# A change to a kernel

A Trainium2 kernel in raw Bass. Each change is traced through the code before it is run; then its result is given, and at the end why.

## The inputs

From the reference program:

~~~python
kernel_name = 'mk_prb_d1_jaxref_r4_a5c8c1'
~~~

The reference program's inputs, by name, type and shape:

~~~text
L0_attn_x: float32 [8, 1024, 256]
L0_attn_Wq: float32 [256, 1024]
L0_attn_bq: float32 [1024]
L0_attn_Wkv: float32 [256, 256]
L0_attn_bkv: float32 [256]
L0_attn_Wo: float32 [1024, 256]
L0_ffn_W_r: float32 [256, 256]
L0_ffn_W_k: float32 [256, 256]
L0_ffn_W_v: float32 [256, 256]
L0_ffn_mu_r: float32 [256]
L0_ffn_mu_k: float32 [256]
~~~

## The kernel

This version passes the check below. Parts that the changes do not touch are left out, as marked.

~~~python
import concourse.bass as bass
from concourse import mybir
from contextlib import ExitStack
B, T, E = 8, 1024, 256
H, D = 8, 128
P = 128
CT = E // P
CHUNK = 256
TPC = CHUNK // P
NC = T // CHUNK
NT = T // P
PAIRS = H // 2
SUB = P // H
STEPS = NT * H
SCALE = float(D) ** -0.5
EPS = 1e-5
MASKED = 1e30
HUGE = 3e38
# ... lines 19 to 28 stand in the diff
SHARED = NT // 2 * H
TURNS = (
    ((0, "FK", 0, 0),
     (1, "XT", 1, 0),
     (4, "Q", 1, 0),
     (6, "Q", 1, 1),
     (10, "FR", 0, 0),
     (10, "Q", 1, 2),
# ... lines 37 to 83 left out
def fillers():
    at = {it: [] for it in range(LAST_IT)}
    for r in range(NT):
        at[WO_AT[r]].append(("WO", r // TPC, r % TPC))
    for c in range(NC):
        for i, kind, ahead, p in TURNS[c]:
            at[c * PER + i].append((kind, c + ahead, p))
    return at
FILL = fillers()
# ... lines 93 to 104 stand in the diff
    for half in range(j, j + n):
        back = 1
        while not halves_of((s - back) % STEPS)[0] <= half < sum(halves_of((s - back) % STEPS)):
            back += 1
        if turned((s - back) % STEPS):
# ... lines 110 to 116 stand in the diff
for k, u in enumerate([u for it in range(SHARED) for u in FILL[it]]):
    G_BANK[u] = (k + 1) % 3
def turns():
    for it in range(LEAD):
        yield 0, it
    for b in range(B - 1):
        for it in range(LEAD, STEPS):
            yield b, it
        for it in range(LEAD):
            yield b, STEPS + it
            yield b + 1, it
    for it in range(LEAD, LAST_IT):
# ... lines 129 to 132 left out
def early(kind):
    return [1] if AT[kind][0] < 0 else []
def absent(b, c):
    return c == NC and b == B - 1
# ... lines 137 to 139 left out
def users_before():
    order = [(None, u) for u in START]
    for b, it in turns():
# ... lines 143 to 147 left out
    last, before = {}, {}
    for b, u in order:
        if u[0] == "S":
            bank = u[1] % 2 + 1
        elif u[0] == "T":
            bank = 3 + (T_FIRST[u[1]] + u[2]) % 2
        else:
            bank = G_BANK.get(u, 0)
        before[b, u] = last.get(bank)
        last[bank] = b, u
# ... lines 158 to 168 stand in the diff
    F, R = mybir.dt.float32, mybir.dt.float32r
    ALU, ACT = mybir.AluOpType, mybir.ActivationFunctionType
    x_v = x_d.rearrange("b (c t p) e -> (b c) p t e", t=TPC, p=P)
    out_v = out_d.rearrange("b (n p) e -> (b n) p e", p=P)
    with ExitStack() as ctx:
        def sb(name, shape, dt=F):
            return ctx.enter_context(nc.sbuf_tensor(name, shape, dt))
        def pb(name, shape):
            return ctx.enter_context(nc.psum_tensor(name, shape, F))
        def sem(name):
            return ctx.enter_context(nc.semaphore(name))
        xt = [sb(f"xt{i}", [P, CT, CHUNK], R) for i in range(2)]
# ... lines 181 to 187 stand in the diff
        wk = [sb(f"wk{i}", [P, CT, E], R) for i in range(2)]
        wkv = [sb(f"wkv{i}", [P, CT, 2 * D], R) for i in range(2)]
        wr = [sb(f"wr{i}", [P, CT, E], R) for i in range(2)]
        kh = [sb(f"kh{i}", [P, CT, CHUNK], R) for i in range(2)]
# ... lines 192 to 204 stand in the diff
        stats = sb("stats", [P, TPC, 6])
        mv = sb("mv", [P, TPC, 2])
        rstd = sb("rstd", [P, TPC])
# ... lines 208 to 210 left out
        qtmp = sb("qtmp", [P, QTMP, 2, CHUNK])
        mix = sb("mix", [P, CT, CHUNK])
        ka = sb("ka", [P, CT, CHUNK])
        gate = sb("gate", [P, TPC, E])
        xn = sb("xn", [P, TPC, E])
        X = sb("X", [P, 10, T // 2])
        bias = sb("bias", [P, 10])
# ... lines 218 to 225 stand in the diff
        pG = pb("pG", [P, 512])
        x_loaded = [sem(f"x_loaded{c}") for c in range(NC)]
        mu_loaded = sem("mu_loaded")
# ... lines 229 to 239 left out
        filled = {k: sem(f"filled_{k}") for k in ("XT", "KV", "KT", "Q", "FK", "FR", "FV", "WO")}
# ... lines 241 to 247 left out
        xt_ready = sem("xt_ready")
        kv_ready = sem("kv_ready")
        kt_hi = sem("kt_hi")
# ... lines 251 to 258 stand in the diff
        q_hi = sem("q_hi")
        q_ready = sem("q_ready")
        q_first = sem("q_first")
# ... lines 262 to 279 left out
        normed = sem("normed")
        turned_ready = sem("turned_ready")
        parked = [sem(f"parked{i}") for i in range(2)]
        landed = [sem(f"landed{i}") for i in range(4)]
        scaled = sem("scaled")
        turned_hi = sem("turned_hi")
        turned_lo = sem("turned_lo")
        t_filled = sem("t_filled")
        t_hi = sem("t_hi")
        t_lo = sem("t_lo")
        pv_done = sem("pv_done")
# ... lines 291 to 305 left out
        LATE = {2: ("wr", slice(0, CT)), 6: ("wv", slice(0, CT)),
                8: ("wo0", slice(0, 2)), 9: ("wo0", slice(2, 4)), 10: ("wo1", slice(0, 2)), 11: ("wo1", slice(2, 4))}
        def x_row(s, lo, hi):
            j, n = halves_of(s)
            return X[:, j:j + n, :].rearrange("p h n -> p (h n)")[:, lo:hi]
        def within_no(b, s):
# ... lines 312 to 319 stand in the diff
            k = G_BANK.get(u, 0)
            return pT[k - 3][:, :] if k > 2 else pS[k - 1][:, 1, :] if k else pG[:, :]
        block = ctx.enter_context(nc.Block())
        @block.sync
        def _(sp):
            sp.dma_start(xtok[:, 0, :, :], x_v[0, :, :, :]).then_inc(x_loaded[0], 16)
            def load(name, src):
                sp.dma_start(STAGE[name], src.rearrange("(t p) n -> p t n", p=P)).then_inc(w_loaded[name], 16)
# ... lines 328 to 330 left out
            sp.wait_ge(w_loaded["wq1"], 16)
            sp.dma_start(xtok[:, 1, :, :], x_v[1, :, :, :]).then_inc(x_loaded[1], 16)
            load("wr", wr_d)
            sp.dma_start(pet[:, CHUNK:T], pet_d[:, CHUNK:T]).then_inc(pet_loaded[1], 16)
            load("wv", wv_d)
            wo_v = wo_d.rearrange("(t p) n -> p t n", p=P)
            for i, name in enumerate(("wo0", "wo1")):
                sp.dma_start(STAGE[name], wo_v[:, i * H // 2:(i + 1) * H // 2, :]).then_inc(w_loaded[name], 16)
            for c in range(2, NC):
                sp.dma_start(xtok[:, c, :, :], x_v[c, :, :, :]).then_inc(x_loaded[c], 16)
            def store(b, c, t):
                sp.wait_ge(out_ready, b * NT + c * TPC + t + 1)
                sp.dma_start(out_v[b * NT + c * TPC + t, :, :], xtok[:, c, t, :]).then_inc(stored[c], 16)
            def reload(b, c):
# ... lines 345 to 382 stand in the diff
                    store(b, r // TPC, r % TPC)
                for r in [r for r in range(1, NT, TPC) if min(WO_AT[r] + 4, LAST_IT - 1) == it]:
                    if b < B - 1:
                        reload(b, r // TPC)
            for c in range(NC):
                sp.wait_ge(stored[c], 16 * TPC * B)
        @block.gpsimd
        def _(pool):
            nc.gpsimd.memset(ident[:, :], 0.0).then_inc(consts, 1)
            nc.gpsimd.memset(half[:, :], -0.5).then_inc(consts, 1)
            nc.gpsimd.memset(mask[:, :], 0.0).then_inc(consts, 1)
# ... lines 394 to 396 left out
            nc.gpsimd.memset(steps_of, MASKED).then_inc(tri_made, 1)
# ... lines 398 to 412 left out
            def split_xt(n):
                pool.wait_ge(xnt_ready, n + 1)
                nc.gpsimd.tensor_tensor(xt[1][:, :, :], xnt[:, :, 1:CHUNK + 1],
                                        xt[0][:, :, :].bitcast(F), ALU.subtract).then_inc(xt_ready, 1)
            def split_v(n, c):
                pool.wait_ge(v_hi, n + 1)
                tiles = slice(c * TPC, (c + 1) * TPC)
                nc.gpsimd.tensor_tensor(v[1][:, tiles, :], kv[:, 0, :].rearrange("p (t n) -> p t n", t=TPC), v[0][:, tiles, :].bitcast(F),
                                        ALU.subtract).then_inc(v_ready, 1)
            def split_q(n, slot, p, i, count=1):
                pool.wait_ge(q_hi, n * PAIRS + p + 1)
                h = 2 * p + i
# ... lines 425 to 454 stand in the diff
                if 0 <= s < STEPS:
                    w = width(s)
                    j = halves_of(s)[0]
                    pool.wait_ge(rec_ready, b * STEPS + s + 1)
                    pool.sem_inc(pool_passed, 1)
                    if packed(s):
                        own = (s % H + 1) * SUB
                        last = x_row(s, s // H * P, (s // H + 1) * P).rearrange("p (i n) -> p i n", i=4)
# ... lines 463 to 474 stand in the diff
                        continue
                    if kind == "XT":
                        split_xt(chunk_no(b, c))
                c, i = it // PER, it % PER
                if it < STEPS:
# ... lines 480 to 483 left out
                    if i == AT["ka_out"][c]:
                        pool.wait_ge(ka_hi, b * NC + c + 1)
                        nc.gpsimd.tensor_tensor(kh[1][:, :, :], ka[:, :, :], kh[0][:, :, :].bitcast(F),
                                                ALU.subtract).then_inc(ka_split, 1)
# ... lines 488 to 507 left out
        def _(act):
# ... lines 509 to 516 left out
            def xt_out(b, c):
# ... lines 518 to 524 left out
                if c % NC:
                    nc.scalar.copy(xnt[:, :, 0:1], xnt[:, :, CHUNK:CHUNK + 1]).then_inc(last_kept, 1)
                high = nc.scalar.copy(xt[0][:, :, :], g)
                if b is None:
                    high.then_inc(xt_first, 1)
# ... lines 530 to 533 left out
                nc.scalar.copy(xnt[:, :, 1:CHUNK + 1], g).then_inc(xnt_ready, 1)
            def kt_out(b, c):
                act.wait_ge(kv_ready, 2 * chunk_no(b, c) + 1)
                k0 = (c % NC) * CHUNK
                nc.scalar.activation(kt[0][:, k0:k0 + CHUNK], kv[:, 0, :], ACT.Copy, scale=-1.0
                                     ).then_inc(kt_hi, 1)
            def v_out(b, c):
                act.wait_ge(v_turned, chunk_no(b, c) + 1)
                if chunk_no(b, c) >= NC:
# ... lines 543 to 548 stand in the diff
                               qtmp[:, p % QTMP, :, :].rearrange("p i (t q) -> p i t q", q=SUB)).then_inc(q_hi, 1)
            def mix_before(n, which):
                if which or n:
                    act.wait_ge(mix_split, 2 * n + which)
                for t in range(CT):
                    m = (1 - which) * CT + t
                    nc.scalar.activation(mix[:, t, :], xnt[:, t, 0:CHUNK], ACT.Copy,
                                         scale=omu[:, m:m + 1]).then_inc(prev_ready, 1)
            def mix_out(n, which):
                if which:
                    act.wait_ge(filled["FK"], n + 1)
                elif n:
                    act.wait_ge(filled["FR"], n)
# ... lines 562 to 582 stand in the diff
                        mix_before(chunk_no(b, c), 1)
                    if i == AT["mixr_out"][c]:
                        mix_out(chunk_no(b, c), 1)
                    if i == AT["ka_out"][c]:
                        act.wait_ge(square_ready, b * NC + c + 1)
                        nc.scalar.copy(kh[0][:, :, :], ka[:, :, :]).then_inc(ka_hi, 1)
                    if i == AT["mixk_prev"][c] and not absent(b, c + 1):
                        act.wait_ge(xnt_ready, chunk_no(b, c + 1) + 1)
# ... lines 591 to 595 left out
                elif it == STEPS + 8 and not absent(b, NC):
                    act.wait_ge(pv_done, (b + 1) * (STEPS // 2))
# ... lines 598 to 634 left out
                if 0 <= first < STEPS and first % 2 == 0:
                    pair = first // 2
# ... lines 637 to 643 left out
                if 0 <= s < STEPS:
# ... lines 645 to 647 left out
                    nc.scalar.activation(x_row(s, 0, w), x_row(s, 0, w), ACT.Exp, bias=bias[:, j:j + 1],
                                         scale=-1.0, accum_out=total[:, j:j + 1]).then_inc(exp_done, 1)
# ... lines 650 to 668 left out
        def _(dve):
            def norm_stats(n):
                slot = n % NC
# ... lines 672 to 682 left out
            def norm_apply(n):
# ... lines 684 to 686 left out
                for t in range(TPC):
                    nc.vector.scalar_tensor_tensor(xn[:, t, :], xtok[:, n % NC, t, :], mv[:, t, 0:1],
                                                   rstd[:, t:t + 1].broadcast_to((P, E)),
                                                   ALU.subtract, ALU.mult).then_inc(xn_ready, 1)
            def kv_out(b, c):
                n = chunk_no(b, c)
                dve.wait_ge(filled["KV"], chunk_no(b, c) + 1)
                g = g_bank("KV", c, 0)
                t0 = (c % NC) * CHUNK
                if n == 1:
# ... lines 697 to 702 stand in the diff
                nc.vector.tensor_scalar(kv[:, 1, :], g[:, CHUNK:2 * CHUNK], bkv[:, 1:2], 0.0, ALU.add, ALU.add
                                        ).then_inc(kv_ready, 1)
            def kt_out(b, c):
                dve.wait_ge(kt_hi, chunk_no(b, c) + 1)
                k0 = (c % NC) * CHUNK
                nc.vector.scalar_tensor_tensor(kt[1][:, k0:k0 + CHUNK], kv[:, 0, :], -1.0,
                                               kt[0][:, k0:k0 + CHUNK].bitcast(F), ALU.mult, ALU.subtract
                                               ).then_inc(kt_ready, 1)
                dve.wait_ge(filled["KT"], chunk_no(b, c) + 1)
                dve.wait_ge(kt_ready, chunk_no(b, c) + 1)
                nc.vector.tensor_copy(kv[:, 0, :], g_bank("KT", c, 0)[:, 0:CHUNK]).then_inc(v_turned, 1)
            def q_out(b, c, p):
                n = chunk_no(b, c)
                dve.wait_ge(filled["Q"], chunk_no(b, c) * PAIRS + p + 1)
                if n * PAIRS + p >= QTMP:
                    dve.wait_ge(q_ready, 2 * (n * PAIRS + p - QTMP + 1))
                    dve.wait_ge(q_first, min(n * PAIRS + p - QTMP + 1, PAIRS))
# ... lines 720 to 722 left out
                for i in range(2):
                    h = 2 * p + i
                    nc.vector.scalar_tensor_tensor(qtmp[:, p % QTMP, i, :],
                                                   g_bank("Q", c, p)[:, i * CHUNK:(i + 1) * CHUNK], bq[:, h:h + 1],
                                                   pet[:, t0:t0 + CHUNK], ALU.add, ALU.add).then_inc(q_sum, 1)
            def token_mix(n, which):
                n = 2 * n + which
                x_now = xnt[:, :, 1:CHUNK + 1]
                dve.wait_ge(prev_ready, n * CT + CT)
                for t in range(CT):
                    m = (1 - which) * CT + t
# ... lines 734 to 739 stand in the diff
                dve.wait_ge(w_hi[name], done)
                nc.vector.tensor_tensor(W[name][1][:, tiles, :], STAGE[name][:, tiles, :],
                                        W[name][0][:, tiles, :].bitcast(F), ALU.subtract).then_inc(w_lo[name], 1)
            def split_first(p):
                dve.wait_ge(q_hi, p + 1)
                nc.vector.tensor_tensor(qt[1][:, 0, :, 2 * p, :],
                                        qtmp[:, p % QTMP, 0, :].rearrange("p (t q) -> p t q", q=SUB),
                                        qt[0][:, 0, :, 2 * p, :].bitcast(F), ALU.subtract).then_inc(q_first, 1)
# ... lines 748 to 750 left out
            nc.vector.tensor_reduce(mask[:, T - SUB:T], steps_of.rearrange("p h c -> p c h"),
                                    mybir.AxisListType.X, ALU.max).then_inc(tri_ready, 1)
            dve.wait_ge(xt_first, 1)
            nc.vector.tensor_tensor(xt[1][:, :, :], g_bank("XT", 0, 0).rearrange("p (t n) -> p t n", t=CT),
                                    xt[0][:, :, :].bitcast(F), ALU.subtract).then_inc(xt_ready, 1)
# ... lines 756 to 776 left out
            def turn(b, it):
                s = it - 2
                if 0 <= s < STEPS:
                    j = halves_of(s)[0]
                    dve.wait_ge(exp_done, b * STEPS + s + 1)
                    nc.vector.reciprocal(rec[:, j:j + 1], total[:, j:j + 1]).then_inc(rec_ready, 1)
                s = it - V_LAG
                if s in TURNED:
                    nk = s // H + 1
                    k = turned_no(b, s)
                    dve.wait_ge(normed, b * N_BODY + N_FIRST[s + 1])
                    if scaled_by_act(s):
                        dve.wait_ge(scaled, b * C_FIRST[STEPS] + C_FIRST[s + 1])
                    if k >= 2:
                        dve.wait_ge(parked[k % 2], 16 * (k // 2))
                    nc.vector.transpose(Y[:, k % 2, :, 0:nk, :].rearrange("p a k c -> p k a c"),
# ... lines 793 to 818 stand in the diff
                    n = chunk_no(b, c)
                    if kind == "XT":
                        if c == NC:
# ... lines 822 to 828 left out
                    elif kind == "FV":
                        dve.wait_ge(tanh_ready, n + 1)
                        dve.wait_ge(filled["FV"], n + 1)
                        nc.vector.scalar_tensor_tensor(gate[:, :, :], gate[:, :, :], 1.0,
                                                       g_bank(kind, c, p).rearrange("p (t n) -> p t n", t=TPC),
                                                       ALU.add, ALU.mult).then_inc(gated_ready, 1)
                        dve.wait_ge(gated_ready, n + 1)
                        nc.vector.scalar_tensor_tensor(xtok[:, c, :, :], gate[:, :, :], 0.5, xtok[:, c, :, :],
                                                       ALU.mult, ALU.add).then_inc(mixed, 1)
# ... lines 838 to 854 left out
                if 0 <= first < STEPS and first % 2 == 0:
                    pair = first // 2
# ... lines 857 to 882 left out
            for b, it in turns():
                turn(b, it)
                if b == 0 and it in LATE:
                    name, tiles = LATE[it]
                    weight_lo(name, tiles, len([x for i, x in LATE.items() if i <= it and x[0] == name]))
        @block.tensor
        def _(pe):
            PASSES = ((0, 0), (0, 1), (1, 0))
            def product(out, terms, start=True, stop=True):
                n = len(terms) * len(PASSES)
                k = 0
                for a, m in terms:
                    for i, j in PASSES:
                        last = nc.tensor.matmul(out, a[i], m[j], start=start and k == 0, stop=stop and k == n - 1)
# ... lines 897 to 925 left out
            def fill(b, u):
# ... lines 927 to 931 left out
                if kind == "XT":
                    pe.wait_ge(xn_ready, n * TPC + TPC)
                    for ct in range(CT):
                        for t in range(TPC):
                            o = ct * CHUNK + t * P
                            last = nc.tensor.transpose(out[:, o:o + P], xn[:, t, ct * P:(ct + 1) * P], ident[:, :])
                elif kind == "KV":
                    pe.wait_ge(xt_ready, n + 1)
                    for i in range(2):
                        last = product(out[:, i * CHUNK:(i + 1) * CHUNK],
                                       [([w[:, ct, i * D:(i + 1) * D] for w in wkv],
                                         [x[:, ct, :] for x in xt]) for ct in range(CT)])
                elif kind == "KT":
                    pe.wait_ge(kv_ready, 2 * n + 2)
                    for t in range(TPC):
                        last = nc.tensor.transpose(out[:, t * P:(t + 1) * P], kv[:, 1, t * P:(t + 1) * P], ident[:, :])
                elif kind == "Q":
                    pe.wait_ge(xt_ready, n + 1)
                    for i in range(2):
                        h = 2 * p + i
                        last = product(out[:, i * CHUNK:(i + 1) * CHUNK],
                                       [([w[:, ct, h * D:(h + 1) * D] for w in wq],
                                         [x[:, ct, :] for x in xt]) for ct in range(CT)])
                elif kind == "FK":
                    pe.wait_ge(mix_split, (b * NC + c) * 2 + 1)
                    for j in range(CT):
                        last = product(out[:, j * CHUNK:(j + 1) * CHUNK],
                                       [([w[:, ct, j * P:(j + 1) * P] for w in wk],
                                         [m[:, ct, :] for m in mh]) for ct in range(CT)])
                elif kind == "FR":
                    pe.wait_ge(mix_split, (b * NC + c) * 2 + 2)
                    for t in range(TPC):
                        last = product(out[:, t * E:(t + 1) * E],
                                       [([m[:, ct, t * P:(t + 1) * P] for m in mh],
                                         [w[:, ct, :] for w in wr]) for ct in range(CT)])
                elif kind == "FV":
                    pe.wait_ge(ka_split, b * NC + c + 1)
                    for t in range(TPC):
                        last = product(out[:, t * E:(t + 1) * E],
                                       [([m[:, ct, t * P:(t + 1) * P] for m in kh],
                                         [w[:, ct, :] for w in wv]) for ct in range(CT)])
                elif kind == "WO":
                    pe.wait_ge(o_hi, (b * NT + c * TPC + p + 1) * PAIRS)
                    for i, j in PASSES:
                        if i:
                            pe.wait_ge(o_lo, (b * NT + c * TPC + p + 1) * PAIRS)
                        for h in range(H):
                            last = nc.tensor.matmul(out[:, 0:E], ot[i][:, h, :], wo[j][:, h, :],
                                                    start=(i, j, h) == (0, 0, 0), stop=i == 1 and h == H - 1)
                last.then_inc(filled[kind], 1)
            def turn(b, it):
                first_row = b == 0
                s = it - T_LAG
                if 0 <= s < STEPS and not turned(s):
                    pe.wait_ge(normed, b * N_BODY + N_FIRST[s + 1])
                    if scaled_by_act(s):
                        pe.wait_ge(scaled, b * C_FIRST[STEPS] + C_FIRST[s + 1])
                    for m, (k, nk) in enumerate(t_banks(s)):
                        u = T_FIRST[s] + m
                        if BEFORE[b, ("T", s, m)]:
                            wait_emptied(*BEFORE[b, ("T", s, m)])
                        for i in range(nk):
                            last = nc.tensor.transpose(pT[u % 2][:, i * P:(i + 1) * P],
                                                       x_row(s, (k + i) * P, (k + i + 1) * P), ident[:, :])
                        last.then_inc(t_filled, 1)
# ... lines 997 to 999 left out
                for u in FILL[it]:
                    if u[0] != "WO" and u != ("KT", NC, 0) and not absent(b, u[1]):
                        fill(b, u)
                part = it - PV_LAG
                if 0 <= part < STEPS:
# ... lines 1005 to 1012 stand in the diff
                            if pair % (PER // 2) == 0:
# ... lines 1014 to 1040 stand in the diff
                    qi = s // H
                    c = qi // TPC
                    w = width(s)
                    n = chunk_no(b, c)
                    if s % PER == 0:
                        pe.wait_ge(kt_ready, n + 1)
                        pe.wait_ge(q_ready, n * H + H)
                        if first_row and s == 0:
                            pe.wait_ge(q_first, PAIRS)
# ... lines 1050 to 1055 left out
                    for a in range(halves):
                        last = product(pS[s % 2][:, a, 0:wn],
# ... lines 1058 to 1095 left out
def kernel(L0_attn_x, L0_attn_Wq, L0_attn_bq, L0_attn_Wkv, L0_attn_bkv, L0_attn_Wo, L0_ffn_W_r, L0_ffn_W_k,
# ... lines 1097 to 1101 left out
    arrays = {
# ... lines 1103 to 1109 left out
        "bq": np.asarray(L0_attn_bq).reshape(H, D).T,
        "bkv": np.asarray(L0_attn_bkv).reshape(2, D).T,
        "mu": np.concatenate([np.asarray(L0_ffn_mu_r).reshape(CT, P), np.asarray(L0_ffn_mu_k).reshape(CT, P)]).T,
        "pet": pe.T,
    }
    arrays = {name: np.ascontiguousarray(a) for name, a in arrays.items()}
    nc = bacc.Bacc("TRN2", target_bir_lowering=False, num_devices=1, dynamic_dma_scratch_size=1024)
# ... lines 1117 to 1123 stand in the diff
~~~

## The check

Each version is built for the chip and then run in the instruction-level simulator with its race detector on. The run must end, and the outputs must be finite and agree with the reference within bounds. A version can fail by a data race, a semaphore race, a deadlock, NaN or inf, wrong values, a read of memory that it has not written, or a refusal by the build. The simulator fills memory that was never written with NaN and refuses most reads of bytes that still belong to an earlier tile.

## Change 1, to the kernel above

~~~diff
--- before.py
+++ after.py
@@ -19,10 +19,16 @@
 T_LAG = 6
 PV_LAG = 8
 V_LAG = 3
-H_LAG = (7, 7)
-L_LAG = (7, 8)
+F_LAG = (4, 4, 4, 4, 4, 4, 4, 4)
+H_LAG = (7, 7, 7, 7, 7, 7, 7, 7)
+L_LAG = ((7, 8), (7, 8), (7, 8), (7, 8), (7, 8), (7, 8), (7, 8), (7, 8))
+MODE = ("0000", "0000", "1111", "1111", "1111", "1111", "1111", "1111")
+SCALED = ()
+EARLY = (0, 0, 0, 0, 0, 0, 0, 0)
 C_LAG = 2
-QTMP = 4
+QTMP = 3
+ADDED = 4
+ADD_ROW = 4
 LEAD = 11
 PER = TPC * H
 LAST_IT = STEPS + LEAD
@@ -93,12 +99,18 @@
 START = [("XT", 0, 0), ("KV", 0, 0), ("Q", 0, 0), ("KT", 0, 0)] + [("Q", 0, p) for p in range(1, PAIRS)]
 def halves_of(s):
     return HALVES[s], 1 if s < SHARED else 2
+def turns_of(s):
+    return int(MODE[s // H][s % H // 2])
 def turned(s):
-    return s >= 16 and s % 2 == 0
+    return s % 2 < turns_of(s)
 def packed(s):
     return s >= H and s % H < 2
+def sign(s):
+    return -1.0 if turned(s) else 1.0
+def summed_by_dma(s):
+    return turned(s) and not packed(s) and s // H >= ADD_ROW
 def zeroed(s):
-    return P - (s % H + 1) * SUB
+    return (s + 1) % 2 * SUB
 def turned_before(s):
     j, n = halves_of(s)
     found = []
@@ -110,7 +122,7 @@
             found.append((TURNED.index((s - back) % STEPS), s < back))
     return found
 def scaled_by_act(s):
-    return not packed(s) and (s > 999)
+    return s in SCALED and not packed(s)
 def width(s):
     return s // H * P + (s % H + 1) * SUB
 G_BANK = dict(zip(START, (0, 1, 2, 3, 4, 0, 2)))
@@ -158,11 +170,13 @@
     return before
 T_FIRST = [sum(len(t_banks(r)) for r in range(s)) for s in range(STEPS + 1)]
 T_BODY = T_FIRST[STEPS]
-N_FIRST = [sum((SUB * 2 if packed(r) else P) > (r % H + 1) * SUB for r in range(s))
-           + sum((not scaled_by_act(r)) + packed(r) for r in range(s)) for s in range(STEPS + 1)]
+N_FIRST = [sum((r + 1) % 2 + (not scaled_by_act(r)) + packed(r) for r in range(s)) for s in range(STEPS + 1)]
 N_BODY = N_FIRST[STEPS]
 TURNED = [s for s in range(STEPS) if turned(s)]
-WITHIN = [s for s in TURNED if packed(s)]
+SUMMED = [s for s in TURNED if summed_by_dma(s)]
+OTHERS = [s for s in TURNED if not summed_by_dma(s)]
+FETCHED = [s for s in range(0, STEPS, 2) if turned(s)]
+WITHIN = [s for s in FETCHED if packed(s)]
 C_FIRST = [sum(1 for r in range(s) if scaled_by_act(r)) for s in range(STEPS + 1)]
 BEFORE = users_before()
 def build(nc, x_d, wq_d, wkv_d, wo_d, wr_d, wk_d, wv_d, bq_d, bkv_d, mu_d, pet_d, out_d, park_d):
@@ -181,7 +195,7 @@
         mh = [sb(f"mh{i}", [P, CT, CHUNK], R) for i in range(2)]
         wv = [sb(f"wv{i}", [P, CT, E], R) for i in range(2)]
         kt = [sb(f"kt{i}", [P, T], R) for i in range(2)]
-        pt = [sb(f"pt{i}", [P, 2, NT, 2 * P], R) for i in range(2)]
+        pt = [sb(f"pt{i}", [P, 2 + i, 2 * NT * P], R) for i in range(2)]
         wo = [sb(f"wo{i}", [P, H, E], R) for i in range(2)]
         gap = sb("gap", [P, 16])
         wq = [sb(f"wq{i}", [P, CT, H * D], R) for i in range(2)]
@@ -192,13 +206,14 @@
         qt = [sb(f"qt{i}", [P, 2, CHUNK // SUB, H, SUB], R) for i in range(2)]
         v = [sb(f"v{i}", [P, NT, D], R) for i in range(2)]
         vs = sb("vs", [P, TPC, D], R)
+        vn = sb("vn", [P, NT, D], R)
         ot = [sb(f"ot{i}", [P, H, P], R) for i in range(2)]
         bq = sb("bq", [P, H])
         mu = sb("mu", [P, 4])
         omu = sb("omu", [P, 4])
         bkv = sb("bkv", [P, 2])
         pet = sb("pet", [P, T])
-        mask = sb("mask", [P, T])
+        mask = sb("mask", [P, T], mybir.dt.bfloat16)
         ident = sb("ident", [P, P])
         xtok = sb("xtok", [P, NC, TPC, E])
         kv = sb("kv", [P, 2, CHUNK])
@@ -218,8 +233,7 @@
         total = sb("total", [P, 10])
         rec = sb("rec", [P, 10])
         Y = sb("Y", [P, 2, 4, NT, 32])
-        Z = sb("Z", [P, 2, 4, NT, 32])
-        steps_of = Z[:, 0, 0, 0:4, :].rearrange("p k c -> p (k c)").rearrange("p (h c) -> p h c", h=H)
+        steps_of = X[:, 9, 0:P].rearrange("p (h c) -> p h c", h=H)
         pS = [pb(f"pS{i}", [P, 2, 512]) for i in range(2)]
         pT = [pb(f"pT{i}", [P, 512]) for i in range(2)]
         pO = pb("pO", [P, 512])
@@ -251,8 +265,11 @@
         kt_ready = sem("kt_ready")
         v_turned = sem("v_turned")
         v_hi = sem("v_hi")
+        v_neg = sem("v_neg")
+        added = [sem(f"added{i}") for i in range(ADDED)]
         v_ready = sem("v_ready")
         vs_zero = sem("vs_zero")
+        x_zero = sem("x_zero")
         vs_loaded = sem("vs_loaded")
         within_lo = sem("within_lo")
         q_sum = sem("q_sum")
@@ -312,8 +329,17 @@
             return b * len(WITHIN) + WITHIN.index(s)
         def turned_no(b, s):
             return b * len(TURNED) + TURNED.index(s)
-        def pt_of(i, s):
-            return pt[i][:, s // 2 % 2, :, s % 2 * P:(s % 2 + 1) * P]
+        def fetched_no(b, s):
+            return b * len(FETCHED) + FETCHED.index(s - s % 2)
+        def added_no(b, s):
+            return b * len(SUMMED) + SUMMED.index(s)
+        def lo_no(b, s):
+            return b * len(OTHERS) + OTHERS.index(s)
+        def pair_no(b, s):
+            return b * (STEPS // 2) + s // 2
+        def pt_of(i, b, s):
+            nk = s // H + 1
+            return pt[i][:, pair_no(b, s) % (2 + i), 0:2 * nk * P].rearrange("p (t a k c) -> p t a k c", t=2, a=4, c=32)
         def chunk_no(b, c):
             return 0 if b is None else b * NC + c
         def g_bank(*u):
@@ -345,38 +371,42 @@
                 sp.wait_ge(stored[c], (b + 1) * (16 * TPC))
                 sp.dma_start(xtok[:, c, :, :], x_v[b * NC + NC + c, :, :, :]).then_inc(x_loaded[c], 16)
             def park(b, s):
-                k, nk = turned_no(b, s), s // H + 1
+                k, m, nk = turned_no(b, s), fetched_no(b, s), s // H + 1
+                t = s % 2
                 sp.wait_ge(turned_ready, k + 1)
-                if k >= 4:
-                    sp.wait_ge(landed[k % 4], 64 * (k // 4))
-                sp.dma_start(park_d[k % 4, :, :, 0:nk * 32],
+                if m >= 4:
+                    sp.wait_ge(landed[m % 4], 64 * (m // 4))
+                sp.dma_start(park_d[m % 4, t, :, :, 0:nk * 32],
                              Y[:, k % 2, :, 0:nk, :].rearrange("p a k c -> p a (k c)")).then_inc(parked[k % 2], 16)
             def fetch(b, s):
-                k, nk = turned_no(b, s), s // H + 1
-                sp.wait_ge(parked[k % 2], 16 * (k // 2 + 1))
-                if k >= 2:
-                    sp.wait_ge(turned_lo, k - 1)
-                    done = (k - 2) // len(TURNED), TURNED[(k - 2) % len(TURNED)]
-                    if done[1] in WITHIN:
-                        sp.wait_ge(within_lo, within_no(*done) + 1)
+                g, m, nk = pair_no(b, s), fetched_no(b, s), s // H + 1
+                tiles = turns_of(s)
+                for t in range(tiles):
+                    k = turned_no(b, s + t)
+                    sp.wait_ge(parked[k % 2], 16 * (k // 2 + 1))
+                if g >= 3:
+                    sp.wait_ge(pv_done, g - 2)
                 for q in range(4):
-                    sp.dma_start(Z[32 * q:32 * (q + 1), k % 2, :, 0:nk, :].rearrange("r a k c -> r a (k c)"),
-                                 park_d[k % 4, :, q, 0:nk * 32].rearrange("(a r) n -> r a n", a=4)
-                                 ).then_inc(landed[k % 4], 16)
+                    rows = pt[1][32 * q:32 * (q + 1), g % 3, 0:tiles * nk * P].bitcast(F)
+                    sp.dma_start(rows.rearrange("r (x n) -> r x n", n=nk * 32),
+                                 park_d[m % 4, 0:tiles, :, q, 0:nk * 32].rearrange("t (a r) n -> r (t a) n", a=4)
+                                 ).then_inc(landed[m % 4], 16)
             def stack(b, c):
                 n = b * NC + c
                 sp.wait_ge(v_ready, n + 1)
                 if n:
                     sp.wait_ge(pv_done, (n * TPC - 1) * PAIRS + 1)
                 tiles = slice(c * TPC, (c + 1) * TPC)
-                for q, i in enumerate((0, 0, 1)):
-                    sp.dma_start(vs[32 * q:32 * (q + 1), :, :].bitcast(F), v[i][0:32, tiles, :].bitcast(F)
+                sp.wait_ge(v_neg, n + 1)
+                for q, part in enumerate((v[0], vn, v[1])):
+                    sp.dma_start(vs[32 * q:32 * (q + 1), :, :].bitcast(F), part[0:32, tiles, :].bitcast(F)
                                  ).then_inc(vs_loaded, 16)
             for b, it in turns():
                 if it < STEPS and it % PER == (2 if it >= PER else 11):
                     stack(b, it // PER)
-                if it - V_LAG - 1 in TURNED:
-                    fetch(b, it - V_LAG - 1)
+                for s in FETCHED:
+                    if s + F_LAG[s // H] == it:
+                        fetch(b, s)
                 if it - V_LAG in TURNED:
                     park(b, it - V_LAG)
                 for r in [r for r in range(NT) if min(WO_AT[r] + 1, LAST_IT - 1) == it]:
@@ -425,30 +455,31 @@
                 nc.gpsimd.tensor_tensor(qt[1][:, slot, :, h, :],
                                         qtmp[:, p % QTMP, i, :].rearrange("p (t q) -> p t q", q=SUB),
                                         qt[0][:, slot, :, h, :].bitcast(F), ALU.subtract).then_inc(q_ready, count)
+            def split_both(n, slot, p):
+                pool.wait_ge(q_hi, n * PAIRS + p + 1)
+                nc.gpsimd.tensor_tensor(qt[1][:, slot, :, 2 * p:2 * p + 2, :].rearrange("p t i q -> p i t q"),
+                                        qtmp[:, p % QTMP, :, :].rearrange("p i (t q) -> p i t q", q=SUB),
+                                        qt[0][:, slot, :, 2 * p:2 * p + 2, :].bitcast(F).rearrange("p t i q -> p i t q"),
+                                        ALU.subtract).then_inc(q_ready, 2)
             def split_mix(n, which):
                 pool.wait_ge(mix_hi, 2 * n + which + 1)
                 nc.gpsimd.tensor_tensor(mh[1][:, :, :], mix[:, :, :], mh[0][:, :, :].bitcast(F),
                                         ALU.subtract).then_inc(mix_split, 1)
             def turn(b, it):
-                for s in [s for s in TURNED if s + L_LAG[s % 2] == it]:
-                    nk = s // H + 1
-                    k = turned_no(b, s)
-                    pool.wait_ge(turned_hi, k + 1)
-                    whole = nk - packed(s)
-                    nc.gpsimd.tensor_tensor(pt_of(1, s)[:, 0:whole, :].rearrange("p k (a c) -> p a k c", a=4),
-                                            Z[:, k % 2, :, 0:whole, :],
-                                            pt_of(0, s)[:, 0:whole, :].rearrange("p k (a c) -> p a k c", a=4).bitcast(F),
-                                            ALU.subtract).then_inc(turned_lo, 1)
-                for kind, c, p in FILL[it - 2] if it > 1 else []:
-                    if absent(b, c):
-                        continue
-                    if kind == "Q":
-                        split_q(chunk_no(b, c), c % 2, p, 1)
+                for s in [s for s in TURNED if s - s % 2 + L_LAG[s // H][s % 2] == it]:
+                    whole = s // H + 1 - packed(s)
+                    pool.wait_ge(turned_hi, fetched_no(b, s) + 1)
+                    low, high = [pt_of(i, b, s)[:, s % 2, :, 0:whole, :].rearrange("p a k c -> p a (k c)") for i in (1, 0)]
+                    if summed_by_dma(s):
+                        k = added_no(b, s)
+                        pool.dma_start(low.bitcast(F), high.bitcast(F), accum_op=ALU.add).then_inc(added[k % ADDED], 16)
+                    else:
+                        nc.gpsimd.tensor_tensor(low, low.bitcast(F), high.bitcast(F), ALU.add).then_inc(turned_lo, 1)
                 for kind, c, p in FILL[it - 1] if it else []:
                     if absent(b, c):
                         continue
                     if kind == "Q":
-                        split_q(chunk_no(b, c), c % 2, p, 0)
+                        split_both(chunk_no(b, c), c % 2, p)
                     elif kind == "KT" and c < NC:
                         split_v(chunk_no(b, c), c)
                 s = it - 2
@@ -463,12 +494,12 @@
                         if own < 2 * SUB:
                             nc.gpsimd.memset(last[:, :, own:2 * SUB], 0.0).then_inc(normed, 1)
                         nc.gpsimd.tensor_scalar(last[:, 1:4, 0:own], last[:, 0:1, 0:own].broadcast_to((P, 3, own)),
-                                                rec[:, j:j + 1], 1.0, ALU.mult, ALU.mult).then_inc(normed, 1)
+                                                rec[:, j:j + 1], sign(s), ALU.mult, ALU.mult).then_inc(normed, 1)
                         pool.wait_ge(normed, b * N_BODY + N_FIRST[s + 1] - 1)
                     elif zeroed(s):
                         nc.gpsimd.memset(x_row(s, w, w + zeroed(s)), 0.0).then_inc(normed, 1)
                     if not scaled_by_act(s):
-                        nc.gpsimd.tensor_scalar(x_row(s, 0, w), x_row(s, 0, w), rec[:, j:j + 1], 1.0,
+                        nc.gpsimd.tensor_scalar(x_row(s, 0, w), x_row(s, 0, w), rec[:, j:j + 1], sign(s),
                                                 ALU.mult, ALU.mult).then_inc(normed, 1)
                 for kind, c, p in FILL[it]:
                     if absent(b, c):
@@ -543,6 +574,8 @@
                     act.wait_ge(vs_loaded, 48 * (chunk_no(b, c) - NC + 1))
                 tiles = slice((c % NC) * TPC, (c % NC + 1) * TPC)
                 nc.scalar.copy(v[0][:, tiles, :], kv[:, 0, :].rearrange("p (t n) -> p t n", t=TPC)).then_inc(v_hi, 1)
+                nc.scalar.activation(vn[:, tiles, :], kv[:, 0, :].rearrange("p (t n) -> p t n", t=TPC), ACT.Copy,
+                                     scale=-1.0).then_inc(v_neg, 1)
             def q_out(b, c, p):
                 act.wait_ge(q_sum, (chunk_no(b, c) * PAIRS + p) * 2 + 2)
                 nc.scalar.copy(qt[0][:, c % 2, :, 2 * p:2 * p + 2, :].rearrange("p t i q -> p i t q"),
@@ -562,21 +595,22 @@
                 act.wait_ge(mix_ready, (2 * n + which + 1) * CT)
                 nc.scalar.copy(mh[0][:, :, :], mix[:, :, :]).then_inc(mix_hi, 1)
             def turn(b, it):
-                for s in [s for s in TURNED if s + H_LAG[s % 2] == it]:
-                    nk = s // H + 1
-                    k = turned_no(b, s)
+                for s in [s for s in FETCHED if s + H_LAG[s // H] == it]:
+                    m = fetched_no(b, s)
                     if b or s // 2 > 1:
-                        act.wait_ge(pv_done, b * (STEPS // 2) + s // 2 - 1)
-                    act.wait_ge(landed[k % 4], 64 * (k // 4 + 1))
-                    nc.scalar.copy(pt_of(0, s)[:, 0:nk, :].rearrange("p k (a c) -> p a k c", a=4),
-                                   Z[:, k % 2, :, 0:nk, :]).then_inc(turned_hi, 1)
+                        act.wait_ge(pv_done, pair_no(b, s) - 1)
+                    act.wait_ge(landed[m % 4], 64 * (m // 4 + 1))
+                    high, raw = [pt_of(i, b, s)[:, 0:turns_of(s), :, :, :].rearrange("p t a k c -> p (t a k c)")
+                                 for i in (0, 1)]
+                    nc.scalar.activation(high, raw.bitcast(F), ACT.Copy, scale=-1.0).then_inc(turned_hi, 1)
                 s = it - T_LAG
                 if 0 <= s < STEPS:
                     for m, (k, nk) in enumerate(t_banks(s)):
                         u = T_FIRST[s] + m
                         act.wait_ge(t_filled, b * T_BODY + u + 1)
-                        nc.scalar.copy(pt_of(0, s)[:, k:k + nk, :],
-                                       pT[u % 2][:, 0:nk * P].rearrange("p (k n) -> p k n", n=P)).then_inc(t_hi, 1)
+                        nc.scalar.copy(pt_of(0, b, s)[:, s % 2, :, k:k + nk, :].rearrange("p a k c -> p k a c"),
+                                       pT[u % 2][:, 0:nk * P].rearrange("p (k a c) -> p k a c", a=4, c=32)
+                                       ).then_inc(t_hi, 1)
                 c, i = it // PER, it % PER
                 if it < STEPS:
                     if i == AT["mixr_prev"][c]:
@@ -697,6 +731,7 @@
                     dve.wait_ge(pet_loaded[1], 16)
                 if not (b is None):
                     dve.wait_ge(v_ready, n)
+                    dve.wait_ge(v_neg, n)
                     dve.wait_ge(filled["KT"], n)
                 nc.vector.scalar_tensor_tensor(kv[:, 0, :], g[:, 0:CHUNK], bkv[:, 0:1], pet[:, t0:t0 + CHUNK],
                                                ALU.add, ALU.add).then_inc(kv_ready, 1)
@@ -734,6 +769,8 @@
                     nc.vector.scalar_tensor_tensor(mix[:, t, :], x_now[:, t, :], mu[:, m:m + 1], mix[:, t, :],
                                                    ALU.mult, ALU.add).then_inc(mix_ready, 1)
             nc.vector.memset(vs[96:P, :, :].bitcast(F), 0.0).then_inc(vs_zero, 1)
+            nc.vector.memset(X[:, 6:9, 0:E], 0.0).then_inc(x_zero, 1)
+            nc.vector.memset(X[:, 9, P:E], 0.0).then_inc(x_zero, 1)
             norm_stats(0)
             nc.vector.memset(xnt[:, :, 0:1], 0.0).then_inc(xnt_zero, 1)
             def weight_lo(name, tiles, done=1):
@@ -793,26 +830,26 @@
                                         x_row(s, 0, nk * P).rearrange("p (k a c) -> p k a c", a=4, c=32)
                                         ).then_inc(turned_ready, 1)
                 s = it - T_LAG
-                for w in [w for w in WITHIN if w + H_LAG[w % 2] + 1 == it]:
-                    last = w // H
-                    dve.wait_ge(turned_hi, turned_no(b, w) + 1)
-                    within = pt_of(0, w)[32:64, last, :].rearrange("p (a c) -> p a c", a=4)
-                    nc.vector.tensor_tensor(within, Z[32:64, turned_no(b, w) % 2, :, last, :], within.bitcast(F),
-                                            ALU.subtract).then_inc(within_lo, 1)
+                for w in [w for w in WITHIN if w + H_LAG[w // H] + 1 == it]:
+                    dve.wait_ge(turned_hi, fetched_no(b, w) + 1)
+                    within, raw = [pt_of(i, b, w)[32:64, 0:turns_of(w), :, w // H, :] for i in (0, 1)]
+                    nc.vector.tensor_tensor(within, raw.bitcast(F), within.bitcast(F), ALU.add).then_inc(within_lo, 1)
                 if 0 <= s < STEPS:
                     for m, (k, nk) in enumerate(t_banks(s)):
                         u = T_FIRST[s] + m
                         dve.wait_ge(t_hi, b * T_BODY + u + 1)
+                        high, low = [pt_of(i, b, s)[:, s % 2, :, :, :].rearrange("p a k c -> p k a c") for i in range(2)]
                         whole = nk - (packed(s) and k + nk == s // H + 1)
                         if whole:
-                            low = nc.vector.tensor_tensor(pt_of(1, s)[:, k:k + whole, :],
-                                                          pT[u % 2][:, 0:whole * P].rearrange("p (k n) -> p k n", n=P),
-                                                          pt_of(0, s)[:, k:k + whole, :].bitcast(F), ALU.subtract)
+                            last = nc.vector.tensor_tensor(low[:, k:k + whole, :, :], high[:, k:k + whole, :, :].bitcast(F),
+                                                           pT[u % 2][:, 0:whole * P].rearrange("p (k a c) -> p k a c", a=4, c=32),
+                                                           ALU.subtract)
                         if whole < nk:
-                            within = pt_of(0, s)[32:64, s // H, :]
-                            low = nc.vector.tensor_tensor(within, pT[u % 2][32:64, whole * P:nk * P], within.bitcast(F),
-                                                          ALU.subtract)
-                        low.then_inc(t_lo, 1)
+                            within = high[32:64, s // H, :, :]
+                            last = nc.vector.tensor_tensor(within, within.bitcast(F),
+                                                           pT[u % 2][32:64, whole * P:nk * P].rearrange("p (a c) -> p a c", a=4),
+                                                           ALU.subtract)
+                        last.then_inc(t_lo, 1)
                 for kind, c, p in FILL[it]:
                     if absent(b, c):
                         continue
@@ -1005,8 +1042,9 @@
                     pair = part // 2
                     nk = part // H + 1
                     plain = nk - packed(2 * pair)
+                    summed = pO[:, 0:2 * P].rearrange("p (t a c) -> p t a c", t=2, a=4)
                     work = [(k, i, j) for i, j in ((0, 0), (1, 0), (0, 1)) for k in range(plain)]
-                    early = len(work) // 2 if nk > 8 else 0
+                    early = EARLY[nk - 1] * plain
                     for n in range(early, len(work)) if part % 2 else range(early):
                         k, i, j = work[n]
                         if n == 0:
@@ -1014,27 +1052,32 @@
                                 pe.wait_ge(v_ready, b * NC + part // PER + 1)
                             if pair or not first_row:
                                 pe.wait_ge(o_lo, b * (STEPS // 2) + pair)
+                            if turned(2 * pair):
+                                pe.wait_ge(turned_hi, fetched_no(b, part) + 1)
                             for s in (2 * pair + 1, 2 * pair):
-                                if turned(s):
-                                    pe.wait_ge(turned_hi, turned_no(b, s) + 1)
-                                else:
+                                if not turned(s):
                                     pe.wait_ge(t_hi, b * T_BODY + T_FIRST[s + 1])
                         if n == 2 * plain:
                             for s in (2 * pair + 1, 2 * pair):
                                 if turned(s):
-                                    pe.wait_ge(turned_lo, turned_no(b, s) + 1)
+                                    if summed_by_dma(s):
+                                        pe.wait_ge(added[added_no(b, s) % ADDED], 16 * (added_no(b, s) // ADDED + 1))
+                                    else:
+                                        pe.wait_ge(turned_lo, lo_no(b, s) + 1)
                                 else:
                                     pe.wait_ge(t_lo, b * T_BODY + T_FIRST[s + 1])
-                        last = nc.tensor.matmul(pO[:, 0:2 * P], v[i][:, k, :], pt[j][:, pair % 2, k, :],
+                        own = (part % H // 2 + 1) * 2 * SUB if k == nk - 1 else P
+                        last = nc.tensor.matmul(summed, (vn if j else v[i])[0:own, k, :],
+                                                pt_of(j, b, part)[0:own, :, :, k, :],
                                                 start=n == 0, stop=n == 3 * nk - 1)
                     if part % 2:
                         if packed(2 * pair):
                             pe.wait_ge(vs_loaded, 48 * (b * NC + part // PER + 1))
-                            for s in (2 * pair, 2 * pair + 1):
-                                if s in WITHIN:
-                                    pe.wait_ge(within_lo, within_no(b, s) + 1)
-                            last = nc.tensor.matmul(pO[:, 0:2 * P], vs[:, part // H % TPC, :],
-                                                    pt[0][:, pair % 2, nk - 1, :], start=False, stop=True)
+                            if 2 * pair in WITHIN:
+                                pe.wait_ge(within_lo, within_no(b, 2 * pair) + 1)
+                            last = nc.tensor.matmul(summed, vs[:, part // H % TPC, :],
+                                                    pt_of(0, b, part)[:, :, :, nk - 1, :],
+                                                    start=False, stop=True)
                         last.then_inc(pv_done, 1)
                 s = it
                 if s < STEPS:
@@ -1117,7 +1160,7 @@
     args = [nc.dram_tensor(name + "_dram", a.shape, mybir.dt.from_np(a.dtype), kind="ExternalInput").ap()
             for name, a in arrays.items()]
     out = nc.dram_tensor("out_dram", (B, T, E), mybir.dt.float32, kind="ExternalOutput").ap()
-    park = nc.dram_tensor("park_dram", (4, P, 4, T // 4), mybir.dt.float32, kind="Internal").ap()
+    park = nc.dram_tensor("park_dram", (4, 2, P, 4, T // 4), mybir.dt.float32, kind="Internal").ap()
     build(nc, *args, out, park)
     r = run_bass_kernel_spmd(nc, [{name + "_dram": a for name, a in arrays.items()}], core_ids=[0])
     return r.results[0]["out_dram"]
~~~

### Trace

1. Hunks in order.
- Constants: F_LAG, H_LAG and L_LAG per row, MODE, QTMP 4→3, ADDED 4, ADD_ROW 4.
- `turned`, `sign`, `summed_by_dma`, `zeroed`, `N_FIRST`, FETCHED, SUMMED, OTHERS: step classes and `normed` counts.
- SBUF: `pt[1]` gets three slots, `vn` is added, `mask` becomes bf16, `steps_of` moves from `Z` to `X[:, 9, 0:P]`, `Z` goes.
- Semaphores `v_neg`, `added`, `x_zero`.
- Sync: `park`, `fetch` (now into `pt[1]`), `stack`.
- Pool: `split_both`, low parts added in place or by an accumulating DMA, sign in the scaling.
- Scalar: `vn`, negated high part, new `pt` layout.
- Vector: X memsets, low parts as high minus value.
- Tensor: `vn` with low parts, `own` rows, new waits.
- `park_d` gets a two-tile dimension.

2. Space per partition: `pt[1]` grows from 16384 to 3*2048*4 = 24576, +8192. `vn` is 8*128*4 = +4096. `Z` was 2*4*8*32*4 = -8192. `mask` is -2048. `qtmp` loses one slot of 2*256*4 = -2048. The sum is 0. `pt[0]` keeps 16384. Space closes.

3. Are the signs consistent? A turned row holds -P, so raw in `pt[1]` is -P. Scalar writes high = round(P) with `scale=-1.0`. Low = raw + high = -(P - high), and `vn if j else v[i]` multiplies it by -v. Unturned: `high - pT`, the same sign. Packed rows 32:64 hold the negative low, and `stack` puts `vn` there; rows 64:96 hold high against `v[1]`. All three passes agree.

4. Class check: MODE gives rows 0 and 1 no turns and rows 2–7 one per pair, the even s. TURNED is thus the old s >= 16 and even, and FETCHED equals it: 24 per batch. `turned_hi` counts once each on both sides.

5. `normed`: an even s adds one memset (packed: own = 16 < 32; otherwise `zeroed` = 16), an odd s none. `(r + 1) % 2` matches. s=2: w = 48, zero to 64, and the matmul has own = (3//2+1)*32 = 64. s=7: w = 128, own = 128. No matmul reads a row past the written part.

6. Transposes still read whole tiles, so columns beyond the padded width need earlier bytes. Who wrote them? The new memsets cover `X[:, 6:9, 0:E]` and `X[:, 9, P:E]`; `steps_of` covers `X[:, 9, 0:P]`. Halves 0–5, and columns past 256 in row 2 (s=18 reads 320:384), depend on HALVES and STAGE, which are left out. Packed steps write their last tile completely. This stays a risk that the printed lines do not settle.

7. `x_zero` has no wait. The later Vector writes into X follow in the same queue, and other engines reach X through later Vector increments. The Trainium skill's PSUM page calls the VectorE queue strict FIFO. That concerns queue order; a wait on a later Vector completion carries it here, since Vector waits on its own semaphores repeatedly in between. No race is visible.

8. Fetch, first: s=16, g=8, m=0, k=0. It waits `parked[0]` >= 16 and `pv_done` >= 6. Slot 8%3 = 2 was last used by pair 5, complete at 6. Fetch is at it=20, while pair 5 (part 11) runs at it=19, so there is no cycle. Last of batch 0: s=62, g=31, m=23: `pv_done` >= 29, `landed[3]` reaches 64*6. `park` for m >= 4 waits for the fetch four earlier. Parks on one `parked` semaphore are separated by the fetch wait on the same queue.

9. Unturned writers of `pt`: the transposes for s=2g run at it=2g+6, when tensor has issued the products through part 2g-3, which ends pair g-2. `t_filled` follows those matmuls, and the tensor page says matmuls complete in program order. Two high slots and three low slots suffice. The fetched tile t=0 and the Vector tile t=1 are disjoint.

10. Accumulating DMA, s=34: row 4, nk=5, k=0. Issued from Pool, the only path the DMA page allows for accumulation, and with no cast (both sides bitcast to F). That page warns that an accumulate beside another access loses writes: raw has landed, because `turned_hi` follows the `landed` wait, and Pool waits `turned_hi`. Tensor waits `added[k % 4]` at 16*(k//4+1). DMA k+4 belongs to a pair at least four later; its `turned_hi` waits for `pv_done` of pair g-2, after tensor consumed k. Increments cannot mix. The scratch is 1024; with `whole` = nk each tile is contiguous, and one run per partition over eight partitions per engine is 8 runs plus completion, so a small ring is plausible, though its exact accounting is not stated.

11. `vn` before its first read: tensor waits `v_ready`, which follows `v_hi`, not `v_neg`. Is `vn` complete? Tensor also waits `t_hi` or `turned_hi`, increments on the same Scalar queue at it=s+6 or later, behind the v copy that let `v_ready` rise. Scalar is FIFO, and existing code already relies on a later Scalar increment: `split_xt` reads `xt[0]` after `xnt_ready`. Reuse of `kv` waits `v_neg`; `stack` waits it too. Closed, with the place of the `v_out` call not printed.

12. QTMP = 3: chunk 0, p=3 now waits `q_ready` >= 2 and `q_first` >= 1. `q_first` comes from `split_first(0)` on Vector itself. If all four starting `q_out` calls preceded it, Vector would block for ever; if the splits are interleaved, it runs. Those lines are left out. Later Qs are spread across iterations (4, 6, 10), and `split_both` at it+1 adds 2, as the wait expects.

13. Operands: `split_both`, the Vector lows and the moving `pt_of` slices have three free dimensions, like the former GpSimd subtract. Each Vector subtract takes one PSUM input. The within add starts both inputs at partition 32. `mask` in bf16 holds 1e30; the reduce into it is a max, which sums nothing.

14. PSUM: `summed` covers the same 256 columns of `pO`. `start` is at n = 0; with a packed pair n never reaches 3*nk-1, and the `vs` product stops the group.

15. Nothing certain to fail emerges. The riskiest new access is the DMA accumulation into `pt[1]`, closed by the `turned_hi` wait before and the `added` wait after. Remaining doubts, in the order met: unwritten X columns, then the starting Q sequence with three slots. The forecast is a pass.

Verdict before the run: it passes the check (chance of passing: 69 in 100).

### Result

The version failed with a data race.

~~~text
RaceCondition: Single-core race (core 0)
READ(vn) without proper synchronization with prior op WRITE(vn) which is Activation instruction #303, but this READ is only synchronized with Activation instructions through #302.
Prior Instruction I-5876 : ACT Activation out=[dt.float32r@vn_set:[[1024, 128], [1, 256]]] in=[dt.float32@kv_set:[[512, 128], [1, 256]], 0, -1, 0] func=ActivationFunctionType.Copy  update:S[v_neg]++1
Current Instruction I-18895 :  PE Matmult wait:S[t_lo]>=57 out=[dt.float32@pO_set:[[512, 128], [1, 256]]] in=[dt.float32r@pt1_set+4096:[[6144, 32], [1, 256]], dt.float32r@vn_set:[[1024, 32], [1, 128]]] start_tensor_calc=False stop_tensor_calc=True tile_size=(32, 128) tile_position=(0, 0)  update:S[pv_done]++1
~~~

## Trying a fix

The message names a PE matmul reading `vn` that is ordered behind Activation instructions only through #302, while the write of `vn` is #303. With `stop` set, 32 rows and offset 4096 in `pt1`, the read fits the pass with `j` = 1 of pair 0 in batch 1: slot 32 % 3 = 2. `v_out` issues the `v[0]` copy and then the `vn` activation. `v_ready` covers only the copy. Step 11 leans on `t_hi`, but Scalar issues the copies of steps 0 and 1 at iterations 6 and 7, likely before this chunk's `v_out`, which belongs to `STEPS + 8`. The new `vn if j else v[i]` operand therefore lacks a wait on `v_neg`. `stack` and `kv_out` already have theirs. The wait belongs before the chunk's first low pass, leaving the high passes free.

~~~diff
--- before.py
+++ after.py
@@ -1059,4 +1059,6 @@
                                     pe.wait_ge(t_hi, b * T_BODY + T_FIRST[s + 1])
                         if n == 2 * plain:
+                            if pair % (PER // 2) == 0:
+                                pe.wait_ge(v_neg, b * NC + part // PER + 1)
                             for s in (2 * pair + 1, 2 * pair):
                                 if turned(s):
~~~

`v_neg` rises once per chunk, so `b * NC + part // PER + 1` counts this chunk's `vn` write, and later pairs follow the wait in PE order. Pair 0 of each chunk has at least one plain tile, so the branch is always reached. The activation follows the `v[0]` copy with no wait between, so no cycle appears, and no space is added. The remaining risk is a second fault in batch 1 or later that this race hid, such as reuse across the batch boundary. Chance of passing: 86 in 100.

The patched version passed the check.

The run confirms that a wait on `v_neg` before a chunk's first product with `vn` clears the race, and no second fault showed; the patched version was not run on a chip. The patch cures the fault. It gives up only the freedom of that third pass to start before the `vn` write, and keeps every part of the change. That `v_out` of the next batch belongs to `STEPS + 8` was inferred from left-out lines, though the try stated it flatly and marked only the order as likely. The message bears out the order: the awaited increments reach only Activation #302, so the `t_hi` copies do not lie behind the `vn` write.

## Why change 1 failed

The rule is the message's: a read must be ordered after the write it reads, by an edge from that write or from something ordered behind it, and an edge from the instruction before the write in the writer's queue does not cover it. Tensor's chunk wait, `v_ready`, comes from `split_v`, which waits only `v_hi`. Before the change that was enough, because Tensor's plain products read only `v[0]` and `v[1]`, and `vn` did not exist. Row 0 is not packed, so no `vs_loaded` wait carries `v_neg` to Tensor either.

On a chip, stale `vn` is possible, but the `vn` write directly follows the `v[0]` copy while Tensor also needs the Pool split, so the write may usually land first; not run.

The trace in hindsight. Step 11 asked the right question and closed it wrongly. It claimed that Tensor's `t_hi` waits lie "on the same Scalar queue at it=s+6 or later, behind the v copy". That was assumed for every chunk. For the first steps of a following batch, `turns()` shows the interleaving that breaks it: `yield b, STEPS + it`, then `yield b + 1, it`. The `v_out` call itself is not printed, and the step noted that but still closed.

The step had rightly traced `v_ready` to `v_hi`, not `v_neg`, so everything rested on those `t_hi` or `turned_hi` waits. Its support from `split_xt` does not transfer, since `xnt_ready` is incremented after the `xt[0]` copy in Scalar order, the reverse case.

Step 2's sum of 0, step 8's counts and step 9's slot reuse recount correctly. The doubts that the trace left remaining, the starting Q sequence with three slots and unwritten X columns, did not show in the patched version, which passed.

To carry over. When a change adds a second write after the one that raises an existing semaphore, give the new readers a wait on the second write, or show for every reader, the first steps of the next batch included, that some other awaited increment is ordered after it.
